# A change to a kernel

A Trainium2 kernel in raw Bass. Each change is traced through the code before it is run; then its result is given, and at the end why.

## The inputs

From the reference program:

~~~python
kernel_name = 'mk_conv_seq_d4_conv_nchw128_r2_a26876'
~~~

The reference program's inputs, by name, type and shape:

~~~text
x: float32 [4, 64, 32, 32]
L0_conv_w1: float32 [64, 64]
L0_conv_b1: float32 [64]
L0_conv_w2: float32 [64, 64]
L0_conv_b2: float32 [64]
L0_conv_w3: float32 [64, 64]
L0_conv_b3: float32 [64]
L0_conv_wd1: float32 [64, 64]
L0_conv_bd1: float32 [64]
L0_conv_wd2: float32 [64, 64]
L0_conv_bd2: float32 [64]
L0_conv_alpha: float32 []
L1_conv_w1: float32 [64, 64, 3, 3]
L1_conv_alpha1: float32 [1]
L1_conv_gamma1: float32 [64]
L1_conv_beta1: float32 [64]
L1_conv_w2: float32 [64, 64, 3, 3]
L1_conv_alpha2: float32 [1]
L1_conv_gamma2: float32 [64]
L1_conv_beta2: float32 [64]
L2_conv_w1: float32 [64, 64, 3, 3]
L2_conv_w2: float32 [64, 64, 3, 3]
L2_conv_gamma1: float32 [64]
L2_conv_beta1: float32 [64]
L2_conv_mean1: float32 [64]
L2_conv_var1: float32 [64]
L2_conv_gamma2: float32 [64]
L2_conv_beta2: float32 [64]
L2_conv_mean2: float32 [64]
L2_conv_var2: float32 [64]
L3_conv_w1: float32 [16, 64]
L3_conv_g1: float32 [16]
L3_conv_b1: float32 [16]
L3_conv_x_min: float32 [16, 4]
L3_conv_x_max: float32 [16, 4]
L3_conv_y_min: float32 [16, 4]
L3_conv_y_max: float32 [16, 4]
L3_conv_g2: float32 [64]
L3_conv_b2: float32 [64]
~~~

## The kernel

This version passes the check below. Parts that the changes do not touch are left out, as marked.

~~~python
from contextlib import ExitStack
import concourse.bass as bass
from concourse import mybir
F32 = mybir.dt.float32
BF16 = mybir.dt.bfloat16
F32R = mybir.dt.float32r
ALU = mybir.AluOpType
ACT = mybir.ActivationFunctionType
AX = mybir.AxisListType
NB, C, H, W = 4, 64, 32, 32
S2 = W // 2
HW = H * W
HALF = H * S2
JT = HW // 128
PITCH = S2 + 1
PAD = 1 + (H + 2) * PITCH + 1
OC, BOX = 16, 4
EPS = 1e-5
MAGIC = 12582912.0
QN, QP = -4.0, 3.0
LEVELS = 15.0
PIECES = 8
LSQ_G = float((C * C * 9 * QP) ** -0.5)
# ... lines 24 to 26 left out
P_COLS = 326
K_ID, K_SWAP, K_SUM8, K_AVGQ, K_IR, K_IR1, K_JW, K_JW1, K_MASK, K_PART, K_EPS = (
    0, 128, 256, 384, 512, 544, 576, 608, 640, 644, 652)
K_MAGIC = 653
K_COLS = 654
HEAD = 6
WA_COLS = 640 + HEAD
NA, NBW = 384, 192
WARM = 7
RELU_DVE = (15,)
SUM_POOL = (0, 1, 2, 3)
D_AFTER = 3
H_BANK, HT_BANK, AVG_BANK = 6, 4, 5
HT_BANKS = (4, 5)
F_BANKS = (6, 6, 4, 4, 5, 2, 0, 7)
F_AVG_BANK = 1
BANKS = ((6, 4, 5, 0), (7, 1, 2, 3))
def c_after(b):
    return 5
def b_after(b):
    return 1 if b == 0 else 0
def attention_uses():
    uses = [("C", 0), ("B", 0)]
    for b in range(NB):
        for t in range(JT):
            uses.append(("S", b * JT + t))
            if b == 0 and t == 1:
                uses.append(("D", 0))
            if b + 1 < NB and t in (b_after(b), c_after(b), D_AFTER):
                uses.append(({b_after(b): "B", c_after(b): "C", D_AFTER: "D"}[t], b + 1))
    return uses
def build(nc, x, wa, wconv, par, cst, out):
    uses = attention_uses()
    by_act, by_dve = [], []
    for n, (kind, _) in enumerate(uses):
        by_act.append((by_act[-1] if by_act else 0) + (kind != "D"))
        by_dve.append((by_dve[-1] if by_dve else 0) + (kind == "D"))
    act_after = {u: by_act[n] for n, u in enumerate(uses)}
    slot_of = {u: n % 3 for n, u in enumerate(uses)}
    with ExitStack() as ctx:
        def sb(name, shape, dt=F32):
            return ctx.enter_context(nc.sbuf_tensor(name, [128] + shape, dt))
        def sem(name):
            return ctx.enter_context(nc.semaphore(name))
        def sems(name, n):
            return [sem(f"{name}{i}") for i in range(n)]
        parm = sb("parm", [P_COLS])
        consts = sb("consts", [K_COLS])
        ident_bf = sb("ident_bf", [128], BF16)
        wq = sb("wq", [4, 6, 128], F32R)
        img = sb("img", [2, NB, PAD], F32R)
        spin = sb("spin", [512], BF16)
        y1 = sb("y1", [NB, HALF])
        box_t = sb("box_t", [3, C * H])
        rows_w = sb("rows_w", [OC, BOX * H])
        wraw = sb("wraw", [4, NA + NBW])
        wtmp = sb("wtmp", [2, NA + NBW])
        w1f = sb("w1f", [OC])
        w1p = sb("w1p", [3, OC], BF16)
        wp = sb("wp", [3, 2 * OC], BF16)
        nb2 = sb("nb2", [1])
        bd = sb("bd", [1])
# ... lines 89 to 117 left out
        def sa(name, shape, dt=F32):
            return att.enter_context(nc.sbuf_tensor(name, [128] + shape, dt))
# ... lines 120 to 140 left out
        x15 = sb("x15", [NB, HALF])
        q_in = sb("q_in", [2, HALF], BF16)
        xi = sb("xi", [NB, HALF], BF16)
        hs = sb("hs", [HALF])
# ... lines 145 to 147 left out
        ps = ctx.enter_context(nc.psum_tensor("ps", [128, 8, 512], F32))
        def slot(u):
            n = slot_of[u]
            return ps[:, 2 * n:2 * n + 2, :].rearrange("q a n -> q (a n)")
        y_of = (y1, y2, y3)
        def block_copy(q, half, copy):
            rows, m = slice(32 * q, 32 * q + 32), 32 * q + 16 * half
            return copy(hblk[rows, :, m:m + 16],
                        ps[rows, HT_BANKS[half], 256 * half:256 * half + 256].rearrange("q (m o) -> q o m", o=OC))
        def image(part, b, kh=1, ds=0, q=slice(0, 128)):
            first = 1 + PITCH * kh + ds
            return img[q, part, b, first:first + H * PITCH].rearrange("q (r s) -> q r s", s=PITCH)[:, :, 0:S2]
        def head(p):
            return wbc[:, 256 + p:257 + p]
        def as_rows(t):
            return t.rearrange("q (r s) -> q r s", s=S2)
        x_in = sems("x_in", NB)
        par_in, wa_in, cst_in, wconv_in = (sem(n) for n in ("par_in", "wa_in", "cst_in", "wconv_in"))
        w_sum, w_fold, w_val, biases = (sem(n) for n in ("w_sum", "w_fold", "w_val", "biases"))
        warm_zero, b_first = sem("warm_zero"), sem("b_first")
        wdd_in, edge_sum, edge_clip = sem("wdd_in"), sem("edge_sum"), sem("edge_clip")
        act_step, d_done = sem("act_step"), sem("d_done")
        bc_ready, d_ready, s_ready = sem("bc_ready"), sem("d_ready"), sem("s_ready")
        max_ready, rz_ready, dz_ready, pv_done = sem("max_ready"), sem("rz_ready"), sem("dz_ready"), sem("pv_done")
        gen = sems("gen", 3)
        hi_done, lo_done, sides_done = sem("hi_done"), sem("lo_done"), sem("sides_done")
        conv_done = sems("conv_done", 4)
        wq_ready = sems("wq_ready", 4)
        wq_zero, borders_zero, hblk_zero = (sem(n) for n in ("wq_zero", "borders_zero", "hblk_zero"))
        tanh_done, wmax_part, wmax_done = sem("tanh_done"), sem("wmax_part"), sem("wmax_done")
        rows_ready, cols_ready, cols_placed = sem("rows_ready"), sem("cols_ready"), sem("cols_placed")
        wp_ready, id_ready = sem("wp_ready"), sem("id_ready")
        ev_var, ev_sqrt, ev_ready = sem("ev_var"), sem("ev_sqrt"), sem("ev_ready")
        bn_stat, bn_own, bn_other, bn_var, bn_sqrt, bn_ready = (sems(n, 2) for n in (
            "bn_stat", "bn_own", "bn_other", "bn_var", "bn_sqrt", "bn_ready"))
        sum_ready = sem("sum_ready")
        q_relu, q_int, q_ready = sem("q_relu"), sem("q_int"), sem("q_ready")
        x15_ready, xi_ready, xi_up = sem("x15_ready"), sem("xi_ready"), sem("xi_up")
        h_raw, h_stat, h_all, h_var, h_sqrt, h_ab, h_ready = (sem(n) for n in (
            "h_raw", "h_stat", "h_all", "h_var", "h_sqrt", "h_ab", "h_ready"))
        tr_ready, hblk_act, hblk_dve = sem("tr_ready"), sem("hblk_act"), sem("hblk_dve")
        t_ready, ts_act, f_ready = sem("t_ready"), sem("ts_act"), sem("f_ready")
        xt_ready, xf_ready = sem("xt_ready"), sem("xf_ready")
        f_stat, f_avg, f_dev_done, f_sqr, f_vavg, f_var, f_sqrt, f_bias, f_scale, f_add = (sem(n) for n in (
            "f_stat", "f_avg", "f_dev_done", "f_sqr", "f_vavg", "f_var", "f_sqrt", "f_bias", "f_scale", "f_add"))
        f_lin, f_sum, f_out, f_out_pool = sem("f_lin"), sem("f_sum"), sem("f_out"), sem("f_out_pool")
        chain = sem("dve_chain")
        pchain = sem("pool_chain")
        stored, f_out_dve = sem("stored"), sem("f_out_dve")
        warm = spin[:]
        block = ctx.enter_context(nc.Block())
        @block.sync
        def _(sp):
            sp.dma_start(xd[:, 0, :], x[:, 0:HALF]).then_inc(x_in[0], 16)
            sp.wait_ge(wa_in, 16)
            sp.dma_start(wdd[:], wa[:, 256 + HEAD:WA_COLS]).then_inc(wdd_in, 16)
            sp.dma_start(parm[:], par).then_inc(par_in, 16)
            sp.dma_start(xd[:, 1, :], x[:, HALF:2 * HALF]).then_inc(x_in[1], 16)
            sp.dma_start(consts[:], cst).then_inc(cst_in, 16)
            for b in range(2, NB):
                sp.dma_start(xd[:, b, :], x[:, b * HALF:(b + 1) * HALF]).then_inc(x_in[b], 16)
            sp.dma_start(wraw[:].rearrange("q k n -> q (k n)"), wconv).then_inc(wconv_in, 16)
            for g in range(4):
                done = range(4 * (g + 1))
                by_dve = sum(o in RELU_DVE for o in done)
                by_pool = sum(o in SUM_POOL for o in done)
                sp.wait_ge(f_out_pool, by_pool)
                if len(done) > by_dve + by_pool:
                    sp.wait_ge(f_out, len(done) - by_dve - by_pool)
                if by_dve:
                    sp.wait_ge(f_out_dve, by_dve)
                sp.dma_start(out[:, 512 * g:512 * (g + 1)],
                             fo[:, 4 * g:4 * g + 4, :].rearrange("q o n -> q (o n)")).then_inc(stored, 16)
            sp.wait_ge(stored, 64)
        @block.tensor
        def _(pe):
            mm = nc.tensor.matmul
            pe.wait_ge(warm_zero, 1)
            def keep_warm(n):
                for _ in range(n):
                    mm(ps[:, 6, :], warm[:, 0:128], warm, start=True, stop=True)
            keep_warm(WARM)
            def wait_slot(n):
                if n >= 3:
                    if uses[n - 3][0] == "D":
                        pe.wait_ge(d_done, by_dve[n - 3])
                    else:
                        pe.wait_ge(act_step, by_act[n - 3])
                        if n == 4:
                            pe.wait_ge(b_first, 2)
# ... lines 238 to 286 left out
            def values(g):
                b, t = divmod(g, JT)
                y = ps[:, 6 + b % 2, :]
                if g == 0:
                    mm(y, wds[:], xd[:, b, :], start=True, stop=False)
                pe.wait_ge(dz_ready, g + 1)
                for p in range(2):
                    last = mm(y[64 * p:64 * p + 64, :], dz[:, g % 4, :], probs[:, g % 3, 512 * p:512 * p + 512],
                              start=False, stop=t == JT - 1)
                last.then_inc(pv_done, 1)
            pe.wait_ge(wa_in, 16)
            for n, (kind, i) in enumerate(uses):
                if kind == "S":
                    scores(n, i)
                    if i == 1:
                        pe.wait_ge(w_sum, 2)
                        mm(ps[:, 7, 0:64], wdd[0:64, 0:128], wds[0:64, 0:64], start=True, stop=True)
                        mm(ps[:, 7, 64:128], b3b[0:64, :], wds[0:64, 0:64], start=True, stop=True).then_inc(w_fold, 1)
                    if i % 2 and i >= 3:
                        values(i - 3)
                        values(i - 2)
                else:
                    project(n, kind, i)
            def arrived(k, b, part):
                if k == 3:
                    pe.wait_ge(q_ready, b + 1)
                else:
                    pe.wait_ge((hi_done, lo_done)[part], NB * k + b + 1)
            def main_taps(k, b, part, begin=True, stop=False):
                arrived(k, b, part)
                for kh in range(3):
                    last = mm(ps[:, BANKS[k % 2][b], :], wq[:, k, kh, :], image(part, b, kh),
                              start=begin and part == kh == 0, stop=stop and kh == 2)
                if stop:
                    last.then_inc(conv_done[k], 1)
            def side_taps(k, even, odd, begin=False, stop=False, stops=None):
                n, down = (3, 0) if k < 2 else (2, 1)
                last = (1 if k < 3 else 0, n - 1)
                for part in range(last[0] + 1):
                    for a in range(n):
                        ends = stops or ((even, odd) if stop else ())
                        end = (part, a) == last
                        o = mm(ps[:, BANKS[k % 2][odd], :], wq[64:128, k, 3 + a, :],
                               image(part, odd, a + down, -1, slice(64, 128)),
                               start=begin and part == a == 0, stop=end and odd in ends)
                        e = mm(ps[:, BANKS[k % 2][even], :], wq[0:64, k, 3 + a, :],
                               image(part, even, a, 1, slice(0, 64)), start=False, stop=end and even in ends)
                for i, last_tap in ((odd, o), (even, e)):
                    last_tap.then_inc(conv_done[k] if i in ends else sides_done, 1)
            swaps = [0]
            def swap_images():
                swaps[0] += 2
                pe.wait_ge(sides_done, swaps[0])
            def swap_image():
                swaps[0] += 1
                pe.wait_ge(sides_done, swaps[0])
            def convolve(k, b, begin=True):
                main_taps(k, b, 0, begin)
                if k < 3:
                    main_taps(k, b, 1, begin)
            def finish(k):
                side_taps(k, 0, 1)
                arrived(k, 3, 0)
                arrived(k, 3, 1)
                side_taps(k, 2, 3, begin=True)
                swap_images()
                side_taps(k, 1, 0, stop=True)
                swap_images()
                side_taps(k, 3, 2, stops=(2,))
                swap_image()
                main_taps(k, 3, 0, begin=False)
                main_taps(k, 3, 1, begin=False, stop=True)
            def keep_busy(n, bank):
                for _ in range(n):
                    mm(ps[:, bank, :], ident_bf[:], spin[:], start=True, stop=True)
            def average(k):
                spare = BANKS[1 - k][3]
                keep_busy(4, spare)
                pe.wait_ge(bn_stat[k], NB)
                mm(ps[:, BANKS[1 - k][1], 0:6 * NB], consts[:, K_SWAP:K_SWAP + 128],
                   st[:, k].rearrange("q b n -> q (b n)"), start=True, stop=True).then_inc(bn_other[k], 1)
                keep_busy((8, 11)[k], spare)
            pe.wait_ge(wq_ready[0], 5)
            pe.wait_ge(borders_zero, 3)
            pe.wait_ge(id_ready, 1)
            pe.wait_ge(gen[0], NB - 1)
            main_taps(0, 0, 0)
            main_taps(0, 0, 1)
            values(NB * JT - 2)
            pe.wait_ge(act_step, act_after[("S", NB * JT - 3)])
            main_taps(0, 1, 0)
            main_taps(0, 1, 1)
            values(NB * JT - 1)
            convolve(0, 2)
            pe.wait_ge(act_step, act_after[("S", NB * JT - 2)])
            finish(0)
            average(0)
            pe.wait_ge(wq_ready[1], 5)
            for b in range(NB - 1):
                convolve(1, b)
            finish(1)
            average(1)
            pe.wait_ge(wq_ready[2], 7)
            for b in range(NB - 1):
                convolve(2, b)
            finish(2)
            pe.wait_ge(wq_ready[3], 7)
            convolve(3, 0)
            convolve(3, 1)
            side_taps(3, 0, 1)
            swap_images()
            side_taps(3, 1, 0, stop=True)
            convolve(3, 2)
            arrived(3, 3, 0)
            side_taps(3, 2, 3, begin=True)
            swap_images()
            side_taps(3, 3, 2, stops=(2,))
            swap_image()
            main_taps(3, 3, 0, begin=False, stop=True)
            pe.wait_ge(wp_ready, 1)
            pe.wait_ge(id_ready, 1)
            def residual(b, s):
                col = xi[:, b, :].rearrange("q (r s) -> q r s", s=S2)[:, :, s]
                pick = ident_bf[:].rearrange("q (p o x) -> q p o x", p=2, x=BOX)
                for x_ in range(BOX):
                    last = mm(ps[32 * x_:32 * x_ + 32, BANKS[1][b], 32 * s:32 * s + 32], col, pick[:, :, :, x_],
                              start=True, stop=True)
                return last
            def bottleneck(*images):
                pe.wait_ge(xi_ready, images[-1] + 1)
                for i in range(3):
                    for b in images:
                        last = mm(ps[32 * b:32 * b + 32, H_BANK, :], wp[:, i, :], xi[:, b, :],
                                  start=i == 0, stop=i == 2)
                return last
            def residuals(b, h):
                pe.wait_ge(xi_ready, b + 1)
                for s in range(8 * h, 8 * h + 8):
                    last = residual(b, s)
                last.then_inc(xt_ready, 1)
# ... lines 427 to 433 left out
            mm(ps[:, AVG_BANK, 0:48], consts[:, K_SUM8:K_SUM8 + 128], h_parts[:].rearrange("q i n -> q (i n)"),
               start=True, stop=True).then_inc(h_all, 1)
            residuals(1, 1)
            keep_busy(2, BANKS[0][3])
# ... lines 438 to 453 left out
            def box_rows(g):
                pe.wait_ge(xf_ready, g + 1)
                for o in range(4 * g, 4 * g + 4):
                    last = mm(ps[:, BANKS[1][g], 128 * (o % 4):128 * (o % 4) + 128], hblk[:, o, :], rows_w[:, o, :],
                              start=True, stop=True)
                last.then_inc(t_ready, 1)
            def box_columns(g):
                pe.wait_ge(ts_act, g + 1)
                for o in range(4 * g, 4 * g + 4):
                    for x_ in range(BOX):
                        last = mm(ps[32 * x_:32 * x_ + 32, F_BANKS[o // 2], 128 * (o % 4):128 * (o % 4) + 128],
                                  ts[:, o, 32 * x_:32 * x_ + 32],
                                  cols_blk[:, BOX * o + x_].rearrange("q b j -> q (b j)"), start=True, stop=True)
                    if o % 2:
                        last.then_inc(f_ready, 1)
            def final_means(h):
                pe.wait_ge(f_stat, h + 1)
                mm(ps[:, F_AVG_BANK, 0:48], consts[:, K_AVGQ:K_AVGQ + 128],
                   st2[:, 8 * h:8 * h + 8, :].rearrange("q o n -> q (o n)"), start=True, stop=True).then_inc(f_avg, 1)
            def final_variances(h):
                pe.wait_ge(f_sqr, h + 1)
                mm(ps[:, F_AVG_BANK, 64:80], consts[:, K_AVGQ:K_AVGQ + 128],
                   f_sq[:, 8 * h:8 * h + 8, :].rearrange("q o n -> q (o n)"), start=True, stop=False)
                mm(ps[:, F_AVG_BANK, 64:80], consts[:, K_AVGQ:K_AVGQ + 128],
                   st2[:, 8 * h:8 * h + 8, 2:6:3], start=False, stop=True).then_inc(f_vavg, 1)
            box_rows(0)
            box_rows(1)
# ... lines 481 to 491 left out
        def _(act):
            act.dma_start(wbc[:], wa[:, 0:256 + HEAD]).then_inc(wa_in, 16)
            def run(o, i, f, **kw):
                return nc.scalar.activation(o, i, f, **kw)
            def b_out(b):
                act.wait_ge(bc_ready, 2 * b + 1)
                run(b32[:, b % 2, :], slot(("B", b)), ACT.Identity, bias=head(P_B1)).then_inc(act_step, 1)
            def c_out(b):
                act.wait_ge(bc_ready, 2 * b + 2)
                run(c32[:, b % 2, :], slot(("C", b))[:, 0:HALF], ACT.Identity, bias=nb2[:], scale=-1.0)\
                    .then_inc(act_step, 1)
            def exponentials(g):
                act.wait_ge(max_ready, g + 1)
                if g >= 3:
                    act.wait_ge(pv_done, g - 2)
                run(probs[:, g % 3, :], slot(("S", g)), ACT.Exp, bias=nmax[:, g:g + 1], scale=-1.0,
                    accum_out=zsum[:, g:g + 1]).then_inc(act_step, 1)
            def image_out(k, b, src, func, **kw):
                run(image(0, b), as_rows(src), func, **kw).then_inc(hi_done, 1)
                run(y_of[k][:, b, :], src, func, **kw).then_inc(gen[k], 1)
            def block0_out(b):
                act.wait_ge(pv_done, JT * (b + 1))
                image_out(0, b, ps[:, 6 + b % 2, :], ACT.Identity, bias=bd[:])
# ... lines 515 to 555 left out
            def inner(b):
                act.wait_ge(conv_done[2], b + 1)
                act.wait_ge(gen[2], b + 1)
                run(tmp[:, b, :], ps[:, BANKS[0][b], :], ACT.Relu, bias=ev_bias[:, 0:1], scale=ev_scale[:, 0:1])\
                    .then_inc(q_relu, 1)
            def outer_out(b):
                act.wait_ge(sum_ready, b + 1)
                image_out(2, b, tmp[:, b, :], ACT.Relu, bias=bn_b[:, 1:2])
            def outer_clip(b):
                act.wait_ge(xi_up, b + 1)
                run(xi[:, b, :], tmpo[:, b, :], ACT.Relu, bias=consts[:, K_MAGIC:K_MAGIC + 1]).then_inc(xi_ready, 1)
# ... lines 567 to 572 left out
            def x_out(b):
                act.wait_ge(xt_ready, 2 * (b + 1))
                run(xf[:, :, 32 * b:32 * b + 32], ps[:, BANKS[1][b], :].rearrange("q (j o) -> q o j", o=OC), ACT.Copy,
                    scale=1.0 / LEVELS).then_inc(xf_ready, 1)
            def rows_out(g):
                act.wait_ge(t_ready, g + 1)
                run(ts[:, 4 * g:4 * g + 4, :].rearrange("q o n -> q (o n)"), ps[:, BANKS[1][g], :], ACT.Copy)\
                    .then_inc(ts_act, 1)
            act.wait_ge(rows_ready, PIECES)
            x_out(0)
            act.wait_ge(h_var, 1)
            run(h_std[:], hmv[:, 1:2], ACT.Sqrt, bias=consts[:, K_EPS:K_EPS + 1], scale=LEVELS ** -2).then_inc(h_sqrt, 1)
            act.wait_ge(h_ab, 2)
            for half in range(2):
# ... lines 587 to 591 left out
            for half in range(2):
                act.wait_ge(tr_ready, half + 1)
                for q in range(2):
                    block_copy(q, half, lambda o, i: run(o, i, ACT.Copy)).then_inc(hblk_act, 1)
            x_out(1)
            rows_out(0)
# ... lines 598 to 602 left out
            def final_sqrt(h):
                act.wait_ge(f_var, h + 1)
                run(f_std[:, 8 * h:8 * h + 8], f_v[:, 8 * h:8 * h + 8], ACT.Sqrt, bias=consts[:, K_EPS:K_EPS + 1],
                    scale=1.0 / 64).then_inc(f_sqrt, 1)
# ... lines 607 to 613 left out
            def final_relu(o):
                act.wait_ge(f_add, o + 1 - len(SUM_POOL))
                run(fo[:, o, :], fo[:, o, :], ACT.Relu, bias=f_b[:, o:o + 1]).then_inc(f_out, 1)
# ... lines 617 to 626 left out
        def _(dve):
            V = nc.vector
            links = [0]
            def link(ins):
                links[0] += 1
                ins.then_inc(chain, 1)
                dve.wait_ge(chain, links[0])
            V.memset(warm, 0.0).then_inc(warm_zero, 1)
            images = img[:].rearrange("q i b n -> q (i b) n").bitcast(F32)
            V.memset(images[:, :, 0:1 + PITCH], 0.0).then_inc(borders_zero, 1)
            V.memset(images[:, :, PAD - 1 - PITCH:PAD], 0.0).then_inc(borders_zero, 1)
            V.memset(images[:, :, 2 * PITCH:2 * PITCH + H * PITCH].rearrange("q i (r s) -> q i r s", s=PITCH)[:, :, :, 0], 0.0)\
                .then_inc(borders_zero, 1)
            dve.wait_ge(wa_in, 16)
            V.tensor_scalar(nb2[:], head(P_B2), -1.0, None, ALU.mult).then_inc(biases, 1)
            V.tensor_tensor(bd[:], head(P_BD1), head(P_BD2), ALU.add).then_inc(biases, 1)
            V.tensor_copy(b3b[:], head(P_B3).to_broadcast([128, 128])).then_inc(w_sum, 1)
            def first_half_of_b():
                dve.wait_ge(bc_ready, 2)
                for cols in (slice(0, 128), slice(128, HALF)):
                    V.tensor_scalar(b32[:, 0, cols], slot(("B", 0))[:, cols], head(P_B1), None, ALU.add)\
                        .then_inc(b_first, 1)
            def value_weights():
                dve.wait_ge(w_fold, 1)
                alpha = head(P_ALPHA)
                V.tensor_scalar(wval[:], ps[:, 7, 0:64], alpha, None, ALU.mult).then_inc(w_val, 1)
                link(V.tensor_scalar(brow[:], ps[:, 7, 64:128], alpha, None, ALU.mult))
            def d_out(b):
                dve.wait_ge(d_ready, b + 1)
                if b >= 2:
                    dve.wait_ge(dz_ready, JT * (b - 1))
                both = slot(("D", b)).rearrange("q (p n) -> q p n", p=2)[:, :, 0:256]
                V.tensor_tensor(d32[:, b % 2].rearrange("q (p t) c -> q p t c", p=2),
                                both.rearrange("q p (t c) -> q p t c", c=C),
                                brow[:].unsqueeze(1).unsqueeze(1).to_broadcast([128, 2, JT // 2, C]), ALU.add)\
                    .then_inc(d_done, 1)
            def normalise(g):
                b, t = divmod(g, JT)
                dve.wait_ge(act_step, act_after[("S", g)])
                V.reciprocal(rz[:, g:g + 1], zsum[:, g:g + 1]).then_inc(rz_ready, 1)
                dve.wait_ge(rz_ready, g + 1)
                if t == 0:
                    dve.wait_ge(d_done, b + 1)
                if g >= 4:
                    dve.wait_ge(pv_done, g - 3)
                V.tensor_scalar(dz[:, g % 4, :], d32[:, b % 2, t, :], rz[:, g:g + 1], None, ALU.mult)\
                    .then_inc(dz_ready, 1)
            def low_part(k, b):
                dve.wait_ge(hi_done, NB * k + b + 1)
                dve.wait_ge(gen[k], b + 1)
                V.tensor_tensor(image(1, b), as_rows(y_of[k][:, b, :]), image(0, b).bitcast(F32), ALU.subtract)\
                    .then_inc(lo_done, 1)
            def place_b(k, src, nbw):
                for half in range(2):
                    q = slice(64 * half, 64 * half + 64)
                    o = slice(64 * (1 - half), 64 * (1 - half) + 64)
                    yield wq[q, k, 3:3 + nbw, o], src[q, NA:NA + 64 * nbw].rearrange("q (a n) -> q a n", n=64)
            def lsq_parts():
                dve.wait_ge(par_in, 16)
                la = parm[:, P_LA:P_LA + 2]
                link(V.tensor_scalar(lsq_t[:], la, LSQ_G, None, ALU.mult))
                link(V.tensor_tensor(lsq[:], la, lsq_t[:], ALU.subtract))
            def lsq_scale():
                link(V.tensor_tensor(lsq[:], lsq_t[:], lsq[:], ALU.add))
                link(V.reciprocal(lsq_r[:], lsq[:]))
            def lsq_gains():
                link(V.tensor_tensor(lsq_sq[:], lsq[:], lsq[:], ALU.mult))
                link(V.tensor_tensor(lsq_gain[:], lsq[:], parm[:, P_L1G:P_L1G + 2], ALU.mult))
            def inner_variances():
                link(V.tensor_scalar(ev_add[:], parm[:, P_L2V:P_L2V + 2], EPS, None, ALU.add))
                V.reciprocal(ev_var_r[:], ev_add[:]).then_inc(ev_var, 1)
            def lsq_clip(k):
                dve.wait_ge(wconv_in, 16)
                link(V.tensor_scalar(wtmp[:, k, :], wraw[:, k, :], lsq_r[:, k:k + 1], QP, ALU.mult, ALU.min))
            def lsq_round(k):
                w = wtmp[:, k, :]
                link(V.tensor_scalar(w, w, QN, MAGIC, ALU.max, ALU.add))
            def lsq_main(k):
                dve.wait_ge(wq_zero, 1)
                V.tensor_scalar(wq[:, k, 0:3, :], wtmp[:, k, 0:NA].rearrange("q (a n) -> q a n", n=128), MAGIC, None,
                                ALU.subtract).then_inc(wq_ready[k], 3)
            def lsq_side(k):
                for o, i in place_b(k, wtmp[:, k, :], 3):
                    V.tensor_scalar(o, i, MAGIC, None, ALU.subtract).then_inc(wq_ready[k], 1)
            def tanh_max(k):
                dve.wait_ge(tanh_done, k - 1)
                V.tensor_reduce(wmax[:, k - 2:k - 1], wraw[:, k, 0:NA], AX.X, ALU.max, apply_absolute_value=True)\
                    .then_inc(wmax_part, 1)
            def tanh_scale():
                dve.wait_ge(wmax_done, 1)
                link(V.tensor_scalar(wden[:], wmax_all[:], 2.0, None, ALU.mult))
                link(V.reciprocal(wden[:], wden[:]))
            def tanh_weights(k):
                n = NA + 128
                w = wtmp[:, k - 2, 0:n]
                dve.wait_ge(wq_ready[k - 2], 5)
                link(V.tensor_scalar(w, wraw[:, k, 0:n], wden[:, k - 2:k - 1], 0.5, ALU.mult, ALU.add))
                link(V.tensor_scalar(w, w, LEVELS, MAGIC, ALU.mult, ALU.add))
                V.tensor_scalar(wq[:, k, 0:3, :], w[:, 0:NA].rearrange("q (a n) -> q a n", n=128), MAGIC,
                                LEVELS / 2, ALU.subtract, ALU.subtract).then_inc(wq_ready[k], 3)
                for o, i in place_b(k, w, 2):
                    V.tensor_scalar(o, i, MAGIC, LEVELS / 2, ALU.subtract, ALU.subtract).then_inc(wq_ready[k], 1)
                dve.wait_ge(wq_ready[k], 5)
                V.memset(wq[0:64, k, 0, 64:128].bitcast(F32), 0.0).then_inc(wq_ready[k], 1)
                V.memset(wq[64:128, k, 2, 0:64].bitcast(F32), 0.0).then_inc(wq_ready[k], 1)
            first_half_of_b()
            dve.wait_ge(wdd_in, 16)
            V.tensor_tensor(wds[:], wdd[:, 128:256], wdd[:, 256:384], ALU.add).then_inc(w_sum, 1)
            for kind, i in uses:
                if kind == "D" and i >= 1:
                    d_out(i)
                if kind != "S":
                    continue
                b, t = divmod(i, JT)
                dve.wait_ge(s_ready, i + 1)
                V.tensor_reduce(nmax[:, i:i + 1], slot(("S", i)), AX.X, ALU.min).then_inc(max_ready, 1)
                if i == 0:
                    value_weights()
# ... lines 745 to 777 left out
            def normalisation(k):
                c = slice(k, k + 1)
                both = ps[:, BANKS[1 - k][1]:BANKS[1 - k][2] + 1, 0:6 * NB]
                V.tensor_copy(both[:, 1, :], st[:, k].rearrange("q b n -> q (b n)")).then_inc(bn_own[k], 1)
                dve.wait_ge(bn_own[k], 1)
                dve.wait_ge(bn_other[k], 1)
                V.bn_aggr(mv[:, k, :], both).then_inc(bn_var[k], 1)
                dve.wait_ge(bn_var[k], 1)
                link(V.scalar_tensor_tensor(bn_mg[:, c], mv[:, k, 0:1], -1.0, lsq_gain[:, c], ALU.mult, ALU.mult))
                dve.wait_ge(bn_sqrt[k], 1)
                link(V.reciprocal(bn_rstd[:, c], bn_std[:, c]))
                V.tensor_tensor(bn_a[:, c], bn_rstd[:, c], lsq_gain[:, c], ALU.mult).then_inc(bn_ready[k], 1)
                V.scalar_tensor_tensor(bn_b[:, c], bn_mg[:, c], bn_rstd[:, c], parm[:, P_L1B + k:P_L1B + k + 1],
                                       ALU.mult, ALU.add).then_inc(bn_ready[k], 1)
                dve.wait_ge(bn_ready[k], 2)
            def inner_normalisation():
                eg, eb, em = (parm[:, p:p + 2] for p in (P_L2G, P_L2B, P_L2M))
                dve.wait_ge(ev_sqrt, 1)
                link(V.tensor_tensor(ev_gain[:], ev_rstd[:], eg, ALU.mult))
                link(V.tensor_tensor(ev_shift[:], em, ev_gain[:], ALU.mult))
                link(V.tensor_tensor(ev_add[:], eb, ev_shift[:], ALU.subtract))
                link(V.tensor_scalar(ev_bias[:], ev_add[:], LEVELS, None, ALU.mult))
                link(V.tensor_scalar(ev_scale[:, 0:1], ev_gain[:, 0:1], 2.0, None, ALU.mult))
                V.tensor_scalar(ev_scale[:, 1:2], ev_gain[:, 1:2], 2.0 / LEVELS, None, ALU.mult).then_inc(ev_ready, 1)
                dve.wait_ge(ev_ready, 1)
            def link_stats(k, b):
                dve.wait_ge(conv_done[k], b + 1)
                V.bn_stats(st[:, k, b, :], ps[:, BANKS[k][b], :]).then_inc(bn_stat[k], 1)
                dve.wait_ge(bn_stat[k], b + 1)
            for b in range(NB - 1):
                link_stats(0, b)
            link_stats(0, 3)
            normalisation(0)
            for b in range(NB):
                low_part(1, b)
            tanh_weights(2)
            tanh_weights(3)
            inner_normalisation()
            for b in range(NB):
                link_stats(1, b)
            normalisation(1)
            def add_residual(b):
                V.scalar_tensor_tensor(tmp[:, b, :], ps[:, BANKS[1][b], :], bn_a[:, 1:2], y1[:, b, :],
                                       ALU.mult, ALU.add).then_inc(sum_ready, 1)
            def round_inner(b):
                v = tmp[:, b, :]
                dve.wait_ge(q_relu, b + 1)
                V.tensor_scalar(q_in[:, b % 2, :], v, MAGIC, MAGIC, ALU.add, ALU.subtract).then_inc(q_int, 1)
                dve.wait_ge(q_int, b + 1)
                V.tensor_scalar(image(0, b), as_rows(q_in[:, b % 2, :]), LEVELS, None, ALU.min).then_inc(q_ready, 1)
            def outer(b):
                v = tmpo[:, b, :]
                dve.wait_ge(conv_done[3], b + 1)
                dve.wait_ge(x15_ready, b + 1)
                link(V.scalar_tensor_tensor(v, ps[:, BANKS[1][b], :], ev_scale[:, 1:2], x15[:, b, :],
                                            ALU.mult, ALU.add))
                if b < NB - 1:
                    V.tensor_scalar(v, v, MAGIC, MAGIC + LEVELS, ALU.add, ALU.min).then_inc(xi_up, 1)
                    return
                link(V.tensor_scalar(xi[:, b, :], v, MAGIC, MAGIC, ALU.add, ALU.subtract))
                dve.wait_ge(xi_ready, b)
                V.tensor_scalar(xi[:, b, :], xi[:, b, :], 0.0, LEVELS, ALU.max, ALU.min).then_inc(xi_ready, 1)
            add_residual(0)
            add_residual(1)
            add_residual(2)
            low_part(2, 0)
            add_residual(3)
            low_part(2, 1)
            low_part(2, 2)
            low_part(2, 3)
            for b in range(NB):
                round_inner(b)
            for b in range(NB):
                outer(b)
            dve.wait_ge(h_raw, 1)
            link(V.bn_stats(hst[:], ps[:, H_BANK, :]))
            V.tensor_tensor(h_parts[:], hst[:].unsqueeze(1).to_broadcast([128, 8, 6]),
                            consts[:, K_PART:K_PART + 8].unsqueeze(2).to_broadcast([128, 8, 6]), ALU.mult)\
                .then_inc(h_stat, 1)
            link(V.tensor_scalar(h_gain[:], parm[:, P_G1:P_G1 + 1], 1.0 / LEVELS, None, ALU.mult))
            dve.wait_ge(h_all, 1)
            V.bn_aggr(hmv[:], ps[:, AVG_BANK, 0:48]).then_inc(h_var, 1)
            dve.wait_ge(h_var, 1)
# ... lines 861 to 866 left out
            dve.wait_ge(hblk_zero, 1)
            for half in range(2):
                dve.wait_ge(tr_ready, half + 1)
                for q in range(2, 4):
                    block_copy(q, half, V.tensor_copy).then_inc(hblk_dve, 1)
            def box(o):
                return ps[:, F_BANKS[o // 2], 128 * (o % 4):128 * (o % 4) + 128]
            def final_stats(o):
                dve.wait_ge(f_ready, o // 2 + 1 if o >= 8 else 2 * (o // 4) + 2)
                return V.bn_stats(st2[:, o, :], box(o))
            def eight(h):
                return slice(8 * h, 8 * h + 8)
            def both(h, first, n=3):
                return ps[:, F_AVG_BANK, first:first + 8 * n].rearrange("q (o n) -> q o n", n=n)
            def final_deviations(h):
                c = eight(h)
                dve.wait_ge(f_avg, h + 1)
                dve.wait_ge(f_stat, h + 1)
                link(V.tensor_reduce(f_mean[:, c], both(h, 0, 6)[:, :, 1:5:3], AX.X, ALU.add))
                V.tensor_tensor(f_dev[:, c], st2[:, c, 1:5:3], f_mean[:, c].unsqueeze(2).to_broadcast([128, 8, 2]),
                                ALU.subtract).then_inc(f_dev_done, 1)
                dve.wait_ge(f_dev_done, h + 1)
                V.scalar_tensor_tensor(f_sq[:, c], f_dev[:, c], 64.0, f_dev[:, c], ALU.mult, ALU.mult)\
                    .then_inc(f_sqr, 1)
            def final_variance(h):
                dve.wait_ge(f_vavg, h + 1)
                V.tensor_reduce(f_v[:, eight(h)], both(h, 64, 2), AX.X, ALU.add).then_inc(f_var, 1)
            def final_scale(h):
                c, p = eight(h), slice(P_G2 + 8 * h, P_G2 + 8 * h + 8)
                dve.wait_ge(f_sqrt, h + 1)
                link(V.reciprocal(f_rstd[:, c], f_std[:, c]))
                V.tensor_tensor(f_a[:, c], f_rstd[:, c], parm[:, p], ALU.mult).then_inc(f_scale, 1)
                dve.wait_ge(f_scale, h + 1)
            def final_shift(h):
                c, p = eight(h), slice(P_BT2 + 8 * h, P_BT2 + 8 * h + 8)
                link(V.tensor_tensor(f_mg[:, c], f_mean[:, c], f_a[:, c], ALU.mult))
                V.tensor_tensor(f_b[:, c], parm[:, p], f_mg[:, c], ALU.subtract).then_inc(f_bias, 1)
            def final_sum(o):
                V.scalar_tensor_tensor(fo[:, o, :], box(o), f_a[:, o:o + 1], xf[:, o, :], ALU.mult, ALU.add)\
                    .then_inc(f_add, 1)
            def final_relu(o):
                dve.wait_ge(f_bias, 2)
                dve.wait_ge(f_add, o + 1 - len(SUM_POOL))
                V.tensor_scalar(fo[:, o, :], fo[:, o, :], f_b[:, o:o + 1], 0.0, ALU.add, ALU.max)\
                    .then_inc(f_out_dve, 1)
# ... lines 912 to 932 left out
                final_sum(o)
            for o in RELU_DVE:
                final_relu(o)
        @block.gpsimd
        def _(pool):
            G = nc.gpsimd
            links = [0]
            def link(ins):
                links[0] += 1
                ins.then_inc(pchain, 1)
                pool.wait_ge(pchain, links[0])
            G.memset(wq[:].bitcast(F32), 0.0).then_inc(wq_zero, 1)
            pool.wait_ge(wq_zero, 1)
            pool.wait_ge(cst_in, 16)
            G.tensor_copy(ident_bf[:], consts[:, K_ID:K_ID + 128]).then_inc(id_ready, 1)
            pool.wait_ge(id_ready, 1)
            def pieces(t):
                n = C * W // PIECES
                return [t[:, n * p:n * (p + 1)] for p in range(PIECES)]
            def edge(i, offset, table):
                n = C // PIECES
                for p in range(PIECES):
                    G.tensor_tensor(edge_buf[i][:, n * W * p:n * W * (p + 1)].rearrange("q (k j) -> q k j", j=W),
                                    parm[:, offset + n * p:offset + n * (p + 1)].unsqueeze(2).to_broadcast([128, n, W]),
                                    consts[:, table:table + W].unsqueeze(1).to_broadcast([128, n, W]), ALU.add)\
                        .then_inc(edge_sum, 1)
                pool.wait_ge(edge_sum, PIECES * (i + 1))
                for v in pieces(edge_buf[i]):
                    G.tensor_scalar(v, v, 1.0, 0.0, ALU.min, ALU.max).then_inc(edge_clip, 1)
            pool.wait_ge(par_in, 16)
            w1 = parm[:, P_W1:P_W1 + OC]
            link(G.memset(wp[:], 0.0))
            link(G.tensor_copy(w1p[:, 0, :], w1))
            link(G.tensor_tensor(w1f[:], w1, w1p[:, 0, :], ALU.subtract))
            link(G.tensor_copy(w1p[:, 1, :], w1f[:]))
            link(G.tensor_tensor(w1p[:, 2, :], w1f[:], w1p[:, 1, :], ALU.subtract))
            link(G.tensor_copy(wp[0:64, :, 0:OC], w1p[0:64]))
            G.tensor_copy(wp[64:128, :, OC:2 * OC], w1p[64:128]).then_inc(wp_ready, 1)
            pool.wait_ge(wp_ready, 1)
            edge(0, P_XMAX, K_IR1)
            edge(1, P_XMIN, K_IR)
            edge(2, P_YMAX, K_JW1)
            edge(3, P_YMIN, K_JW)
            pool.wait_ge(edge_clip, 4 * PIECES)
            for hi, lo in zip(pieces(edge_buf[2]), pieces(edge_buf[3])):
                G.tensor_tensor(lo, hi, lo, ALU.subtract).then_inc(cols_ready, 1)
            for hi, lo in zip(pieces(edge_buf[0]), pieces(edge_buf[1])):
                G.tensor_tensor(hi, hi, lo, ALU.subtract).then_inc(rows_ready, 1)
            pool.wait_ge(wmax_part, 2)
            G.partition_all_reduce(wmax_all[:], wmax[:], 128, bass.bass_isa.ReduceOp.max).then_inc(wmax_done, 1)
            pool.wait_ge(wmax_done, 1)
            pool.wait_ge(pv_done, NB * JT)
            G.memset(hblk[:], 0.0).then_inc(hblk_zero, 1)
            pool.wait_ge(hblk_zero, 1)
            pool.wait_ge(ev_ready, 1)
            for b in range(NB):
                pool.wait_ge(gen[2], b + 1)
                G.tensor_scalar(x15[:, b, :], y3[:, b, :], LEVELS, ev_bias[:, 1:2], ALU.mult, ALU.add)\
                    .then_inc(x15_ready, 1)
            def pool_sum(o):
                pool.wait_ge(f_lin, SUM_POOL.index(o) + 1)
                G.tensor_tensor(fo[:, o, :], fo[:, o, :], xf[:, o, :], ALU.add).then_inc(f_sum, 1)
                pool.wait_ge(f_sum, SUM_POOL.index(o) + 1)
                G.tensor_scalar(fo[:, o, :], fo[:, o, :], 0.0, None, ALU.max).then_inc(f_out_pool, 1)
            pool.wait_ge(xf_ready, NB)
            for o in SUM_POOL:
                pool_sum(o)
def constants():
# ... lines 1001 to 1003 left out
    k[:, K_ID:K_ID + 128] = np.eye(128)
    k[:, K_SWAP:K_SWAP + 128] = q[:, None] == (q[None] + 64) % 128
    k[:, K_SUM8:K_SUM8 + 128] = q[:, None] % 16 == q[None] % 16
    k[:, K_AVGQ:K_AVGQ + 128] = (q[:, None] // 32 == q[None] // 32) / 64
# ... lines 1008 to 1019 left out
def kernel(**inputs):
# ... lines 1021 to 1025 left out
    def twice(m, axis=0):
        return np.concatenate([m, m], axis=axis)
    l0 = {n: a["L0_conv_" + n] for n in ("w1", "w2", "w3", "wd1", "wd2")}
    def diagonal(m):
        z = np.zeros_like(m)
        return np.concatenate([np.concatenate([m, z], axis=1), np.concatenate([z, m], axis=1)])
    def column(v, n=1):
        return np.tile(np.ravel(v), n)[:, None]
    head = [column(a["L0_conv_" + n], 2) for n in ("b1", "b2", "b3", "bd1", "bd2")]
    head.append(column(a["L0_conv_alpha"], 128))
    wa = np.concatenate([twice(twice(l0["w1"].T), 1), diagonal(l0["w2"].T)] + head + [
        twice(twice(l0["w3"]), 1), diagonal(l0["wd1"].T), diagonal(l0["wd2"].T)], axis=1)
    def taps(w, picks):
        t = w.transpose(1, 2, 3, 0)
        return np.concatenate([np.concatenate([t[:, kh, kw, :] for kh, kw in picks[p]], axis=1) for p in range(2)])
# ... lines 1041 to 1046 left out
    def everywhere(v):
        return np.broadcast_to(np.ravel(v)[None], (128, np.size(v)))
# ... lines 1049 to 1061 left out
    args = [nc.dram_tensor(n, v.shape, mybir.dt.from_np(v.dtype), kind="ExternalInput").ap() for n, v in sent.items()]
    args.append(nc.dram_tensor("out", (128, OC * 128), F32, kind="ExternalOutput").ap())
# ... lines 1064 to 1068 left out
~~~

## The check

Each version is built for the chip and then run in the instruction-level simulator with its race detector on. The run must end, and the outputs must be finite and agree with the reference within bounds. A version can fail by a data race, a semaphore race, a deadlock, NaN or inf, wrong values, a read of memory that it has not written, or a refusal by the build. The simulator fills memory that was never written with NaN and refuses most reads of bytes that still belong to an earlier tile. The race detector takes semaphore waits and drains, with what follows from them, as order. Queue order serves between TensorE's matmuls and transposes, except in the row-tile case below; on another engine it does not order a compute instruction's write after an earlier compute instruction's read, whatever the distance. It also counts as data races, when nothing orders them, two engines on one PSUM bank and 32-partition quadrant, reads included; two matmuls from different row tiles of one tiling mode into one bank and quadrant; and two Pool instructions in which different Q7 cores both read or both write the same 16 partitions, the cores being counted from each operand's start partition. A wait on an engine's compute instruction covers its earlier compute instructions. Most reads of SBUF or PSUM bytes last written under another tensor's name are refused, padding included.

## Change 1, to the kernel above

~~~diff
--- before.py
+++ after.py
@@ -73,7 +73,11 @@
         parm = sb("parm", [P_COLS])
         consts = sb("consts", [K_COLS])
         ident_bf = sb("ident_bf", [128], BF16)
-        wq = sb("wq", [4, 6, 128], F32R)
+        wq = sb("wq", [2, 6, 128], F32R)
+        w2 = sb("w2", [5, 192], F32R)
+        w3 = sb("w3", [3, 192], BF16)
+        w3x = sb("w3x", [3, 192], BF16)
+        img3 = sb("img3", [NB, PAD], BF16)
         img = sb("img", [2, NB, PAD], F32R)
         spin = sb("spin", [512], BF16)
         y1 = sb("y1", [NB, HALF])
@@ -157,6 +161,9 @@
         def image(part, b, kh=1, ds=0, q=slice(0, 128)):
             first = 1 + PITCH * kh + ds
             return img[q, part, b, first:first + H * PITCH].rearrange("q (r s) -> q r s", s=PITCH)[:, :, 0:S2]
+        def image3(b, kh=1, ds=0, q=slice(0, 128)):
+            first = 1 + PITCH * kh + ds
+            return img3[q, b, first:first + H * PITCH].rearrange("q (r s) -> q r s", s=PITCH)[:, :, 0:S2]
         def head(p):
             return wbc[:, 256 + p:257 + p]
         def as_rows(t):
@@ -172,7 +179,7 @@
         gen = sems("gen", 3)
         hi_done, lo_done, sides_done = sem("hi_done"), sem("lo_done"), sem("sides_done")
         conv_done = sems("conv_done", 4)
-        wq_ready = sems("wq_ready", 4)
+        wq_ready, w3x_in, img3_zero = sems("wq_ready", 4), sem("w3x_in"), sem("img3_zero")
         wq_zero, borders_zero, hblk_zero = (sem(n) for n in ("wq_zero", "borders_zero", "hblk_zero"))
         tanh_done, wmax_part, wmax_done = sem("tanh_done"), sem("wmax_part"), sem("wmax_done")
         rows_ready, cols_ready, cols_placed = sem("rows_ready"), sem("cols_ready"), sem("cols_placed")
@@ -207,6 +214,9 @@
             for b in range(2, NB):
                 sp.dma_start(xd[:, b, :], x[:, b * HALF:(b + 1) * HALF]).then_inc(x_in[b], 16)
             sp.dma_start(wraw[:].rearrange("q k n -> q (k n)"), wconv).then_inc(wconv_in, 16)
+            sp.wait_ge(wq_ready[3], 4)
+            for half in range(2):
+                sp.dma_start(w3x[64 * half:64 * half + 64], w3[64 - 64 * half:128 - 64 * half]).then_inc(w3x_in, 16)
             for g in range(4):
                 done = range(4 * (g + 1))
                 by_dve = sum(o in RELU_DVE for o in done)
@@ -312,27 +322,53 @@
                     pe.wait_ge(q_ready, b + 1)
                 else:
                     pe.wait_ge((hi_done, lo_done)[part], NB * k + b + 1)
+            def main_weights(k, b, kh):
+                if k < 2:
+                    return wq[:, k, kh, :]
+                if k == 2:
+                    return w2[:, kh, 64 * (b % 2):64 * (b % 2) + 128]
+                return (w3, w3x)[b % 2][:, kh, 0:128]
+            def side_weights(k, b, q, a):
+                if k < 2:
+                    return wq[q, k, 3 + a, :]
+                return w2[q, 3 + a, 64 * (b % 2):64 * (b % 2) + 128]
             def main_taps(k, b, part, begin=True, stop=False):
                 arrived(k, b, part)
+                if k == 3 and b % 2:
+                    pe.wait_ge(w3x_in, 32)
                 for kh in range(3):
-                    last = mm(ps[:, BANKS[k % 2][b], :], wq[:, k, kh, :], image(part, b, kh),
+                    last = mm(ps[:, BANKS[k % 2][b], :], main_weights(k, b, kh),
+                              image(part, b, kh) if k < 3 else image3(b, kh),
                               start=begin and part == kh == 0, stop=stop and kh == 2)
                 if stop:
                     last.then_inc(conv_done[k], 1)
             def side_taps(k, even, odd, begin=False, stop=False, stops=None):
                 n, down = (3, 0) if k < 2 else (2, 1)
-                last = (1 if k < 3 else 0, n - 1)
-                for part in range(last[0] + 1):
+                last = (1, n - 1)
+                for part in range(2):
                     for a in range(n):
                         ends = stops or ((even, odd) if stop else ())
                         end = (part, a) == last
-                        o = mm(ps[:, BANKS[k % 2][odd], :], wq[64:128, k, 3 + a, :],
+                        o = mm(ps[:, BANKS[k % 2][odd], :], side_weights(k, odd, slice(64, 128), a),
                                image(part, odd, a + down, -1, slice(64, 128)),
                                start=begin and part == a == 0, stop=end and odd in ends)
-                        e = mm(ps[:, BANKS[k % 2][even], :], wq[0:64, k, 3 + a, :],
+                        e = mm(ps[:, BANKS[k % 2][even], :], side_weights(k, even, slice(0, 64), a),
                                image(part, even, a, 1, slice(0, 64)), start=False, stop=end and even in ends)
                 for i, last_tap in ((odd, o), (even, e)):
                     last_tap.then_inc(conv_done[k] if i in ends else sides_done, 1)
+            def side_taps3(even, odd, begin=(), stop=()):
+                top, low = slice(0, 64), slice(64, 128)
+                pe.wait_ge(w3x_in, 32)
+                for a in range(2):
+                    for to_even in (True, False):
+                        for b in (even, odd):
+                            q = low if to_even == (b == even) else top
+                            o = top if to_even else low
+                            last = mm(ps[o, BANKS[1][b], :], (w3, w3x)[b % 2][q, a, 128:192],
+                                      image3(b, a + 1, -1, q) if to_even else image3(b, a, 1, q),
+                                      start=b in begin and a == 0, stop=b in stop and a == 1)
+                            if a == 1 and not to_even and b in stop:
+                                last.then_inc(conv_done[3], 1)
             swaps = [0]
             def swap_images():
                 swaps[0] += 2
@@ -386,22 +422,18 @@
                 convolve(1, b)
             finish(1)
             average(1)
-            pe.wait_ge(wq_ready[2], 7)
+            pe.wait_ge(wq_ready[2], 8)
             for b in range(NB - 1):
                 convolve(2, b)
             finish(2)
-            pe.wait_ge(wq_ready[3], 7)
-            convolve(3, 0)
-            convolve(3, 1)
-            side_taps(3, 0, 1)
-            swap_images()
-            side_taps(3, 1, 0, stop=True)
-            convolve(3, 2)
+            pe.wait_ge(wq_ready[3], 4)
+            pe.wait_ge(img3_zero, 1)
+            main_taps(3, 0, 0)
+            main_taps(3, 1, 0)
+            side_taps3(0, 1, stop=(0, 1))
+            main_taps(3, 2, 0)
             arrived(3, 3, 0)
-            side_taps(3, 2, 3, begin=True)
-            swap_images()
-            side_taps(3, 3, 2, stops=(2,))
-            swap_image()
+            side_taps3(2, 3, begin=(3,), stop=(2,))
             main_taps(3, 3, 0, begin=False, stop=True)
             pe.wait_ge(wp_ready, 1)
             pe.wait_ge(id_ready, 1)
@@ -719,16 +751,32 @@
             def tanh_weights(k):
                 n = NA + 128
                 w = wtmp[:, k - 2, 0:n]
+                taps = w[:, 0:NA].rearrange("q (a n) -> q a n", n=128)
+                sides = w[:, NA:n].rearrange("q (a n) -> q a n", n=64)
+                def out(o, i):
+                    V.tensor_scalar(o, i, MAGIC, LEVELS / 2, ALU.subtract, ALU.subtract).then_inc(wq_ready[k], 1)
+                def zero(o):
+                    V.memset(o, 0.0).then_inc(wq_ready[k], 1)
                 dve.wait_ge(wq_ready[k - 2], 5)
                 link(V.tensor_scalar(w, wraw[:, k, 0:n], wden[:, k - 2:k - 1], 0.5, ALU.mult, ALU.add))
                 link(V.tensor_scalar(w, w, LEVELS, MAGIC, ALU.mult, ALU.add))
-                V.tensor_scalar(wq[:, k, 0:3, :], w[:, 0:NA].rearrange("q (a n) -> q a n", n=128), MAGIC,
-                                LEVELS / 2, ALU.subtract, ALU.subtract).then_inc(wq_ready[k], 3)
-                for o, i in place_b(k, w, 2):
-                    V.tensor_scalar(o, i, MAGIC, LEVELS / 2, ALU.subtract, ALU.subtract).then_inc(wq_ready[k], 1)
-                dve.wait_ge(wq_ready[k], 5)
-                V.memset(wq[0:64, k, 0, 64:128].bitcast(F32), 0.0).then_inc(wq_ready[k], 1)
-                V.memset(wq[64:128, k, 2, 0:64].bitcast(F32), 0.0).then_inc(wq_ready[k], 1)
+                if k == 3:
+                    out(w3[:, :, 0:128], taps)
+                    out(w3[:, 0:2, 128:192], sides)
+                    dve.wait_ge(wq_ready[3], 2)
+                    zero(w3[0:64, 0, 64:128])
+                    zero(w3[64:128, 2, 0:64])
+                    return
+                dve.wait_ge(wq_zero, 2)
+                out(w2[:, 0:3, 0:128], taps)
+                out(w2[:, 0:3, 128:192], taps[:, :, 0:64])
+                out(w2[0:64, 3:5, 64:128], sides[0:64])
+                out(w2[64:128, 3:5, 0:64], sides[64:128])
+                out(w2[64:128, 3:5, 128:192], sides[64:128])
+                dve.wait_ge(wq_ready[2], 5)
+                zero(w2[0:64, 0, 64:128].bitcast(F32))
+                zero(w2[64:128, 2, 0:64].bitcast(F32))
+                zero(w2[64:128, 2, 128:192].bitcast(F32))
             first_half_of_b()
             dve.wait_ge(wdd_in, 16)
             V.tensor_tensor(wds[:], wdd[:, 128:256], wdd[:, 256:384], ALU.add).then_inc(w_sum, 1)
@@ -804,15 +852,14 @@
                 dve.wait_ge(conv_done[k], b + 1)
                 V.bn_stats(st[:, k, b, :], ps[:, BANKS[k][b], :]).then_inc(bn_stat[k], 1)
                 dve.wait_ge(bn_stat[k], b + 1)
-            for b in range(NB - 1):
+            inner_normalisation()
+            for b in range(NB):
                 link_stats(0, b)
-            link_stats(0, 3)
             normalisation(0)
             for b in range(NB):
                 low_part(1, b)
             tanh_weights(2)
             tanh_weights(3)
-            inner_normalisation()
             for b in range(NB):
                 link_stats(1, b)
             normalisation(1)
@@ -824,7 +871,7 @@
                 dve.wait_ge(q_relu, b + 1)
                 V.tensor_scalar(q_in[:, b % 2, :], v, MAGIC, MAGIC, ALU.add, ALU.subtract).then_inc(q_int, 1)
                 dve.wait_ge(q_int, b + 1)
-                V.tensor_scalar(image(0, b), as_rows(q_in[:, b % 2, :]), LEVELS, None, ALU.min).then_inc(q_ready, 1)
+                V.tensor_scalar(image3(b), as_rows(q_in[:, b % 2, :]), LEVELS, None, ALU.min).then_inc(q_ready, 1)
             def outer(b):
                 v = tmpo[:, b, :]
                 dve.wait_ge(conv_done[3], b + 1)
@@ -845,6 +892,7 @@
             low_part(2, 1)
             low_part(2, 2)
             low_part(2, 3)
+            dve.wait_ge(img3_zero, 1)
             for b in range(NB):
                 round_inner(b)
             for b in range(NB):
@@ -942,7 +990,8 @@
                 ins.then_inc(pchain, 1)
                 pool.wait_ge(pchain, links[0])
             G.memset(wq[:].bitcast(F32), 0.0).then_inc(wq_zero, 1)
-            pool.wait_ge(wq_zero, 1)
+            G.memset(w2[:].bitcast(F32), 0.0).then_inc(wq_zero, 1)
+            pool.wait_ge(wq_zero, 2)
             pool.wait_ge(cst_in, 16)
             G.tensor_copy(ident_bf[:], consts[:, K_ID:K_ID + 128]).then_inc(id_ready, 1)
             pool.wait_ge(id_ready, 1)
@@ -981,6 +1030,8 @@
             pool.wait_ge(wmax_part, 2)
             G.partition_all_reduce(wmax_all[:], wmax[:], 128, bass.bass_isa.ReduceOp.max).then_inc(wmax_done, 1)
             pool.wait_ge(wmax_done, 1)
+            G.memset(img3[:], 0.0).then_inc(img3_zero, 1)
+            pool.wait_ge(img3_zero, 1)
             pool.wait_ge(pv_done, NB * JT)
             G.memset(hblk[:], 0.0).then_inc(hblk_zero, 1)
             pool.wait_ge(hblk_zero, 1)
~~~

### Trace

1. The diff, hunk by hunk.
   - Allocations: `wq` drops to two convolutions; `w2` [5,192] F32R, `w3` and `w3x` [3,192] BF16 and `img3` [4,580] BF16 are new.
   - `image3` views `img3`; semaphores `w3x_in` and `img3_zero` are added.
   - SP: a wait for `wq_ready[3]` at 4, then two DMAs from `w3` to `w3x`.
   - PE: `main_weights`, `side_weights` and `side_taps3`; the conv 3 sequence loses its `swap_images` waits; the waits become 8 and 4.
   - DVE: `tanh_weights` is rewritten; `inner_normalisation` moves ahead of `link_stats(0, ·)`; `round_inner` writes `image3`; a wait on `img3_zero` is added.
   - Pool: memsets of `w2` and `img3`; the first wait on `wq_zero` becomes 2.

2. Space. Before, `wq` took 4·6·128·4 = 12288 B. Now `wq` 6144, `w2` 3840, `w3` 1152, `w3x` 1152 and `img3` 4·580·2 = 4640 make 16928 B. Growth is 4640 B per partition. Many allocations are left out, so no total can be formed.

3. Counts on `wq_ready`. For k = 2 there are five `out` calls, a wait at 5, then three `zero` calls: 8, as PE waits. For k = 3 there are two `out`, a wait at 2, then two `zero`: 4, as SP and PE wait. `wq_zero` is raised twice by Pool; `lsq_main` waits for 1 (`wq`, the first memset) and `tanh_weights(2)` waits for 2. All the counts agree.

4. Does `w2` give swapped outputs for odd images? Main window 64:192 gives columns 64:128 then a copy of 0:64, so the output halves swap. Sides, rows 64:128: 0:64 = sides, 64:128 = zero from Pool, 128:192 = sides. Window 0:128 sends odd-column input to the top half, window 64:192 to the low half. Rows 0:64 hold sides only in 64:128, so the other half is zero in both windows. The zeroed tap blocks are repeated at 128:192. `w2` is wholly written by Pool first. The arithmetic holds.

5. `side_taps3` by hand. Even b: `to_even` takes rows 64:128 into partitions 0:64 with shift -1 and row a+1; the other direction takes rows 0:64 into 64:128 with shift +1 and row a. This equals the old pair of side taps. Odd b has swapped input: rows 0:64 go to the top, rows 64:128 to the low half, using `w3x`, the half-swapped `w3`. The output is unswapped, matching `x15`.

6. Do two row tiles meet in one bank and quadrant now that the swap waits are gone? Bank 7 (b=0): quadrants 0-1 only from rows 64:128, quadrants 2-3 only from rows 0:64. Bank 1 (b=1): top from top, low from low. Banks 2 and 3 repeat this. The main taps use the full array, another tiling mode. The pairing closes it.

7. Start flags and `conv_done[3]`. For bank 3, `start` at a = 0 is given once per half. The Trainium skill's PSUM page says such a start clears the bits of the bank in the quadrants written, so neither half clears the other, and `main_taps(3, 3, ..., begin=False)` adds. Increments: b=0, b=1, b=2 from side taps, b=3 from the main tap, so 1, 2, 3, 4 as `outer` expects. The wait covers PE's earlier matmuls, the unincremented top half included.

8. `img3`. Pool zeros it wholly; DVE waits `img3_zero` before `round_inner(0)` and PE before `main_taps(3, 0, 0)`. Largest end: 1 + 34 + 544 = 579 within 580. Data arrive through `q_ready`, and `arrived(3, 3, 0)` stands before the side taps of 2 and 3. For `q_in[:, b % 2]`, the write at b = 2 comes after `dve.wait_ge(q_int, 2)`, whose instruction follows the read at b = 0. Integers 0 to 15 and half-integers up to 7.5 are exact in BF16.

9. The moved `inner_normalisation`. It waits for `ev_sqrt`, raised by ACT in lines left out. If ACT issued that after a wait for `bn_var[0]`, the two would block each other; those lines are not printed, so nothing is concluded. Its rewrite of `ev_add` follows the read by the reciprocal, since `ev_sqrt` comes from `ev_var`.

10. Who writes each byte of `w3` before the DMA reads it? The source is `w3[64 - 64 * half:128 - 64 * half]`, every tap and column: 3·192 = 576 elements per partition. Writers:
    - `out(w3[:, :, 0:128], taps)`: taps 0-2, columns 0:128.
    - `out(w3[:, 0:2, 128:192], sides)`: taps 0 and 1 only.
    - the two `zero` calls: inside columns 0:128.

    No line writes `w3[:, 2, 128:192]`. Pool memsets `wq`, `w2` and `img3`, not `w3`. That leaves 64 BF16 elements, 128 B per partition, unwritten on all 128 partitions.

11. Is that gap read? Half 0 reads partitions 64:128 in full and half 1 reads 0:64 in full, so both DMAs read it. The wait `sp.wait_ge(wq_ready[3], 4)` orders the written parts and does nothing for the gap. Matmuls never consume it: main taps take 0:128 and side taps stop at a = 1, in `w3` and in `w3x`. So output values would not be spoilt, but the copy itself reads memory that was never written, and the check counts that as a failure. The memory there holds the simulator's NaN.

12. Weighing. Weights, tiles, counts and order close on the printed lines; the hidden place of `ev_sqrt` stays open as a possible deadlock. The unwritten third side block of `w3`, read by both `w3x` DMAs, is met on every schedule that gets that far. The forecast is a refusal at the first such DMA as a read of never-written memory; a report of NaN on the way is the nearest alternative.

Verdict before the run: it reads memory that it has not written, or goes out of bounds (chance of passing: 14 in 100).

### Result

The version read memory that it had not written, or went out of bounds.

~~~text
RuntimeError: Attempt to read data for sbuf tensor w3 (id: 11) accessed memory that's partially uninitialized
~~~

## Trying a fix

Steps 10 and 11 found this fault: the message's `w3` is the source of both `w3x` DMAs, and its "partially uninitialized" part is `w3[:, 2, 128:192]`. The repair can write that block before the copy. A third `zero` does so, and both waits on `wq_ready[3]` must count it.

~~~diff
--- before.py
+++ after.py
@@ -215,5 +215,5 @@
                 sp.dma_start(xd[:, b, :], x[:, b * HALF:(b + 1) * HALF]).then_inc(x_in[b], 16)
             sp.dma_start(wraw[:].rearrange("q k n -> q (k n)"), wconv).then_inc(wconv_in, 16)
-            sp.wait_ge(wq_ready[3], 4)
+            sp.wait_ge(wq_ready[3], 5)
             for half in range(2):
                 sp.dma_start(w3x[64 * half:64 * half + 64], w3[64 - 64 * half:128 - 64 * half]).then_inc(w3x_in, 16)
@@ -427,5 +427,5 @@
                 convolve(2, b)
             finish(2)
-            pe.wait_ge(wq_ready[3], 4)
+            pe.wait_ge(wq_ready[3], 5)
             pe.wait_ge(img3_zero, 1)
             main_taps(3, 0, 0)
@@ -767,4 +767,5 @@
                     zero(w3[0:64, 0, 64:128])
                     zero(w3[64:128, 2, 0:64])
+                    zero(w3[:, 2, 128:192])
                     return
                 dve.wait_ge(wq_zero, 2)
~~~

The new `zero` fills the only unwritten block of `w3`. Two `out` and three `zero` calls make 5, the count SP and PE now await, so the copy follows every write. No space is added. Reaching the copy means that DVE had passed `inner_normalisation`, so the deadlock left open over `ev_sqrt` is ruled out. A fault in the later convolution 3 or in left-out lines could still show; a pass is likelier. Chance of passing: 82 in 100.

The patched version passed the check.

The run confirms that the block now has a writer before the copy; the patched version was not run on a chip. The patch cures the fault and keeps the whole change, at the price of one more DVE memset of a block that no matmul reads. Another place would do: SP could copy only columns 0:128 of all taps and 128:192 of the first two, with the counts on `w3x_in` raised to match (not run). The try's sentence that both waits on `wq_ready[3]` must count the new `zero` is too strong: only SP's wait must. No matmul reads that block, the new `zero` is DVE's last increment there, and so a PE wait at 4 would still cover the four earlier writes (not run).

## Why change 1 failed

The check's own rule decides: a DMA's read of SBUF bytes that the version has not written fails, even where the bytes are only copied. Before the change, Pool's memset covered the whole of `wq`, and no printed DMA copied weights out of it. By the code, a chip would only copy stale bytes into a block of `w3x` that no matmul uses, so the result would be unharmed (not run).

The trace in hindsight. Step 10 decided it, and step 11 rightly found that both DMAs read the gap and no matmul uses it.

Step 4 is false in "The zeroed tap blocks are repeated at 128:192". Only `w2[64:128, 2, 128:192]` is a repeat; `w2[0:64, 0, 64:128]` lies inside both windows and needs none. The step's conclusion stands.

Step 9 rested on left-out ACT lines. The patched version keeps `inner_normalisation` in its new place and passes, so the possible deadlock is not there. The pass also bears out, for the simulator, steps 3, 6 and 7 on counts, row tiles and start flags; the patch raised the last count of step 3 from 4 to 5. Step 2's open total is settled too: the build fitted.

To carry over. When a tensor is filled by sliced writes and then read, by a DMA or by an engine, subtract the union of the writes from the range read. Under this check, a block whose values nothing uses still needs a writer before most reads, a DMA's included, or has to be left out of them.
